# Start-up reordering in the gated-experts kernel: weight norms and scales, per-job scale tables, and the first job's gate product

A Trainium2 kernel in raw Bass, reviewed for correctness before it was run.

## The reference

~~~python
import numpy as np
import jax
import jax.numpy as jnp
def _softmax(x, axis=-1):
    return jax.nn.softmax(x, axis=axis)
def _gelu(x):
    return jax.nn.gelu(x, approximate=True)
def _silu(x):
    return jax.nn.silu(x)
def _sigmoid(x):
    return jax.nn.sigmoid(x)
def _layernorm(x, axis=-1, eps=1e-05):
    m = jnp.mean(x, axis=axis, keepdims=True)
    v = jnp.var(x, axis=axis, keepdims=True)
    return (x - m) / jnp.sqrt(v + eps)
def _scatter_add(tgt, idx, src, axis=0):
    return tgt.at[idx].add(src)
def _segment_sum(src, seg, n):
    return jax.ops.segment_sum(src, seg, n)
kernel_name = 'mk_flamingo_gated_d1_seqx_r4_8c2ff1'
def setup_inputs(seed: int=0):
    np.random.seed(seed)
    _w = jnp.asarray
    def _rec_inputs():
        import jax
        import jax.numpy as jnp
        _rk = jax.random.key(seed)
        x = -0.000125 + 0.9999 * jax.random.normal(jax.random.fold_in(_rk, 1), (4, 512, 512), jnp.float32)
        _lenS = 512 - jax.random.randint(jax.random.fold_in(_rk, 7), (4,), 0, max(1, 512 // 4) + 1, jnp.int32)
        _lenS2 = 512 - jax.random.randint(jax.random.fold_in(_rk, 8), (4,), 0, max(1, 512 // 4) + 1, jnp.int32)
        itok_BxS_13_99985 = jax.random.randint(jax.random.fold_in(_rk, 11), (4, 512), 13, 99986, jnp.int32)
        _ctx_2048P = jax.random.normal(jax.random.fold_in(_rk, 12), (4, 16, 512), jnp.float32)
        _ctx_2048c = jax.random.dirichlet(jax.random.fold_in(_rk, 512), 0.3 * jnp.ones((16,), jnp.float32), (4, 512))
        _ctx_2048t = jnp.einsum('bsk,bkd->bsd', _ctx_2048c, _ctx_2048P)
        _ctx_2048t = _ctx_2048t * jax.lax.rsqrt(jnp.mean(jnp.square(_ctx_2048t)) + 1e-12) * 0.953939
        ctx_2048 = 6.82029e-06 + 0.0200006 * (_ctx_2048t + 0.3 * jax.random.normal(jax.random.fold_in(_rk, 612), (4, 512, 512), jnp.float32))
        _g = jax.random.normal(jax.random.fold_in(_rk, 9001), (2, 1), jnp.float32)
        _g = jnp.sign(_g) * jnp.maximum(jnp.abs(_g), 1.0) + (_g == 0) * 1.0
        g_xattn = _g[0]
        g_ffn = _g[1]
        return (x, itok_BxS_13_99985, ctx_2048, g_xattn, g_ffn)
    x, itok_BxS_13_99985, ctx_2048, g_xattn, g_ffn = _rec_inputs()
    def _L0_xattn_setup():
        import jax, jax.numpy as jnp
        import numpy as np
        B, S, D = (4, 1024, 512)
        E = 4
        F = 2048 // E
        VOCAB = 25000
        key = jax.random.key(seed)
        k1, k2, k3, k4, k5 = jax.random.split(key, 5)
        hidden_states = jax.random.normal(k1, (B, S, D), dtype=jnp.float32)
        token_ids = jax.random.randint(k2, (B, S), 0, VOCAB, dtype=jnp.int64)
        Wg = jax.random.normal(k3, (E, F, D), dtype=jnp.float32) * 0.02
        Wu = jax.random.normal(k4, (E, F, D), dtype=jnp.float32) * 0.02
        Wd = jax.random.normal(k5, (E, D, F), dtype=jnp.float32) * 0.02
        return {'hidden_states': hidden_states, 'token_ids': token_ids, 'Wg': Wg, 'Wu': Wu, 'Wd': Wd}
    _L0_xattn_all = _L0_xattn_setup()
    _L0_xattn_in = {k: v for k, v in _L0_xattn_all.items() if k in ()}
    del _L0_xattn_all
    def _L0_ffn_setup():
        import jax, jax.numpy as jnp
        import numpy as np
        E4M3_MAX = 448.0
        def _quant_e4m3(t):
            amax = jnp.max(jnp.abs(t)).astype(jnp.float32)
            scale = jnp.maximum(amax / E4M3_MAX, 1e-12)
            fp8 = (t.astype(jnp.float32) / scale).astype(jnp.float8_e4m3fn)
            return (fp8, scale)
        def _scaled_mm(a_fp8, b_fp8, sa, sb):
            acc = jnp.matmul(a_fp8.astype(jnp.float32), b_fp8.astype(jnp.float32))
            return (acc * (sa * sb)).astype(jnp.bfloat16)
        key = jax.random.key(seed)
        k1, k2 = jax.random.split(key)
        x = jax.random.normal(k1, (4, 512, 512), dtype=jnp.bfloat16)
        weight = (jax.random.normal(k2, (512, 512), dtype=jnp.bfloat16) * 0.02).astype(jnp.bfloat16)
        return {'x': x, 'weight': weight}
    _L0_ffn_all = _L0_ffn_setup()
    _L0_ffn_in = {k: v for k, v in _L0_ffn_all.items() if k in ('weight',)}
    del _L0_ffn_all
    return {'x': x, 'itok_BxS_13_99985': itok_BxS_13_99985, 'ctx_2048': ctx_2048, 'g_xattn': g_xattn, 'g_ffn': g_ffn, 'L0_ffn_weight': _L0_ffn_in['weight']}
def reference(x, itok_BxS_13_99985, ctx_2048, g_xattn, g_ffn, L0_ffn_weight):
    import jax
    import jax.numpy as jnp
    def _L0_xattn_ref(hidden_states, token_ids, Wg, Wu, Wd):
        import jax, jax.numpy as jnp
        import numpy as np
        B, S, D = (4, 1024, 512)
        E = 4
        F = 2048 // E
        VOCAB = 25000
        tokens_per_expert = VOCAB // E
        tid = jnp.clip(token_ids, 0, VOCAB - 1)
        expert_ids = jnp.minimum(tid // tokens_per_expert, E - 1)
        out = jnp.zeros_like(hidden_states)
        for e in range(E):
            g = jax.nn.silu(jnp.einsum('bsd,fd->bsf', hidden_states, Wg[e]))
            u = jnp.einsum('bsd,fd->bsf', hidden_states, Wu[e])
            y = jnp.einsum('bsf,df->bsd', g * u, Wd[e])
            out = jnp.where((expert_ids == e)[..., None], y, out)
        return out
    def _L0_ffn_ref(x, weight):
        import jax, jax.numpy as jnp
        import numpy as np
        E4M3_MAX = 448.0
        def _quant_e4m3(t):
            amax = jnp.max(jnp.abs(t)).astype(jnp.float32)
            scale = jnp.maximum(amax / E4M3_MAX, 1e-12)
            fp8 = (t.astype(jnp.float32) / scale).astype(jnp.float8_e4m3fn)
            return (fp8, scale)
        def _scaled_mm(a_fp8, b_fp8, sa, sb):
            acc = jnp.matmul(a_fp8.astype(jnp.float32), b_fp8.astype(jnp.float32))
            return (acc * (sa * sb)).astype(jnp.bfloat16)
        w_fp8, w_scale = _quant_e4m3(weight)
        x2d = x.reshape(-1, x.shape[-1])
        x_fp8, x_scale = _quant_e4m3(x2d)
        out2d = _scaled_mm(x_fp8, w_fp8.T, x_scale, w_scale)
        return out2d.reshape(*x.shape[:-1], out2d.shape[-1])
    x = x + jnp.tanh(g_xattn[0]) * _L0_xattn_ref(_layernorm(x, axis=-1), itok_BxS_13_99985, ctx_2048, ctx_2048, ctx_2048)
    x = x + jnp.tanh(g_ffn[0]) * _L0_ffn_ref(_layernorm(x, axis=-1), L0_ffn_weight)
    return x
_drawn_inputs = setup_inputs
def setup_inputs(seed=0):
    import zlib
    import numpy as np
    out = dict(_drawn_inputs(seed))
    spreads = {}
    factors = {}
    for name, (base, spread) in spreads.items():
        noise = np.random.default_rng([zlib.crc32(name.encode()), seed]).standard_normal(out[name].shape)
        drawn = base * np.exp(spread * noise) if base else spread * noise
        out[name] = jnp.asarray(drawn.astype(out[name].dtype))
    for name, factor in factors.items():
        out[name] = (out[name] * factor).astype(out[name].dtype)
    return out
~~~

## The kernel before

This version passed the check below.

Parts that the change does not touch are left out, as marked.

~~~python
from contextlib import ExitStack
import concourse.bass as bass
from concourse import mybir
ALU = mybir.AluOpType
ACT = mybir.ActivationFunctionType
AX = mybir.AxisListType
F32 = mybir.dt.float32
F16 = mybir.dt.float16
BF16 = mybir.dt.bfloat16
I32 = mybir.dt.int32
I16 = mybir.dt.int16
P = 128
VOCAB = 25000
EPS = 1e-5
H_SHIFT = 10
EXP_MASK = 0x7F800000
ONE = 1 << 23
BIAS = 127
ROW_MIN, ROW_MAX = 34, 104
NB = 8
NF = 4
E4M3_MAX = 448.0
def gated_experts_kernel(nc, x, ids, ctx_t, g_x, g_f, wf_t, out):
    T, D = x.shape
    E = ctx_t.shape[0]
    K = D // P
    TILES = T // P
    JOBS = TILES + E - 1
    C = ids.shape[1]
    PER = VOCAB // E
    assert ids.shape == (P, C) and P * C == T and D * 4 == 2048
    with ExitStack() as stack:
        def sb(name, shape, dt):
            return stack.enter_context(nc.sbuf_tensor(name, shape, dt))
        def psum(name, shape, dt):
            return stack.enter_context(nc.psum_tensor(name, shape, dt))
        def sem(name):
            return stack.enter_context(nc.semaphore(name))
# ... lines 39 to 135 left out
        y8 = sb("y8", [P, NB, D], BF16)
        a_ps = psum("a_ps", [P, D], F32)
        y_ps = psum("y_ps", [P, D], F32)
        hT_ps = psum("hT_ps", [P, D], F32)
# ... lines 140 to 143 left out
        m_ps = psum("m_ps", [P, 512], F32)
        f_ps = [a_ps, y_ps, hT_ps, zT_ps]
        qT_ps = [n_ps[:, :].bitcast(BF16), r_ps[:, :].bitcast(BF16), c_ps[:, :].bitcast(BF16)]
        NQ = len(qT_ps)
        base_ps = r_ps[:, 0:E]
        start_ps = c_ps[:, 64:64 + E + 1]
        sort_ps = c_ps[:, 0:TILES]
        ids_loaded, g_loaded, wf_loaded = sem("ids_loaded"), sem("g_loaded"), sem("wf_loaded")
        w_loaded = [sem(f"w_loaded{e}") for e in range(E)]
        x_gathered = [sem(f"x_gathered{i}") for i in range(TILES)]
        stored = sem("stored")
        pool_const, pool_fill = sem("pool_const"), sem("pool_fill")
        route = sem("route")
        sums_done, sort_done = sem("sums_done"), sem("sort_done")
        onehot_done = sem("onehot_done")
        tokens_ready, jobs_ready = sem("tokens_ready"), sem("jobs_ready")
        tanh_done = sem("tanh_done")
        last_squares = sem("last_squares")
        squares_done, norms_done, norms_read = sem("squares_done"), sem("norms_done"), sem("norms_read")
        w_scales, job_scales = sem("w_scales"), sem("job_scales")
        wfs_done = sem("wfs_done")
        wf_step, wf_max_done, wf_scaled = sem("wf_step"), sem("wf_max_done"), sem("wf_scaled")
        nmr1_done, nmr2_done = sem("nmr1_done"), sem("nmr2_done")
        w_hi_done, w_lo_done = sem("w_hi_done"), sem("w_lo_done")
        bn1_done, mv1_done, var1_done, rstd1_done = sem("bn1_done"), sem("mv1_done"), sem("var1_done"), sem("rstd1_done")
        bn2_done, mv2_done, var2_done, rstd2_done = sem("bn2_done"), sem("mv2_done"), sem("var2_done"), sem("rstd2_done")
        h_done, hT_done = sem("h_done"), sem("hT_done")
        hT_hi_done, hT_lo_done = sem("hT_hi_done"), sem("hT_lo_done")
        a_done, az_done, silu_done, z_done, zT_done = sem("a_done"), sem("az_done"), sem("silu_done"), sem("z_done"), sem("zT_done")
        zT_hi_done, zT_lo_done, y_done, x1_done = sem("zT_hi_done"), sem("zT_lo_done"), sem("y_done"), sem("x1_done")
        h2_done, rmax_done = sem("h2_done"), sem("rmax_done")
        wfv_done, wfe_done, wfm_done, wft_done, wfq_done = (sem("wfv_done"), sem("wfe_done"), sem("wfm_done"),
                                                            sem("wft_done"), sem("wfq_done"))
        xm_step, xmax_done = sem("xm_step"), sem("xmax_done")
        v_done, ve_done, vm_done, vt_done = sem("v_done"), sem("ve_done"), sem("vm_done"), sem("vt_done")
# ... lines 179 to 181 left out
        M_OFF = 64 - BIAS
        SCALES = [(-1, BIAS + 15 - M_OFF),
# ... lines 184 to 186 left out
        S_W, INV_A, Z_MUL, INV_Y = range(4)
        def w_scale(e, n):
            return w_bits[:, e, n:n + 1].bitcast(F32)
        def chunk(t, i, k):
            return t[:, bass.ds(i * D + k * P, P)]
        def block_of(t, i):
            return t[:, bass.ds(i * D, D)]
        def w_block(t, e, k):
            return t[:, bass.ds(e * (K * D) + k * D, D)]
        STORE_LAG = 5
        def on_pool(i):
            return i % 4 != 0 and i < TILES - 1
        block = stack.enter_context(nc.Block())
        @block.sync
        def _(sp):
            sp.dma_start(ids_s[:, :], ids).then_inc(ids_loaded, 16)
            for e in range(E):
                if e == 2:
                    sp.wait_ge(x_gathered[1], 16)
                sp.dma_start(w32[:, e * K * D:(e + 1) * K * D].rearrange("p (k f) -> p k f", k=K),
                             ctx_t[e].rearrange("(k p) f -> p k f", p=P)).then_inc(w_loaded[e], 16)
            sp.dma_start(wf[:, :].rearrange("p (k f) -> p k f", k=K),
                         wf_t.rearrange("(k p) f -> p k f", p=P)).then_inc(wf_loaded, 16)
        @block.gpsimd
        def _(pool):
# ... lines 212 to 238 left out
            for n, (coef, off) in enumerate(SCALES):
                pool.memset(scale_coef[:, n:n + 1], float(coef))
                ins = pool.memset(scale_off[:, n:n + 1], float(off * ONE))
            ins.then_inc(pool_const, 1)
            pool.memset(ones_f[:, :], 1.0).then_inc(pool_const, 1)
            pool.wait_ge(pool_const, 12)
# ... lines 245 to 249 left out
            def rstd_first(i):
                pool.wait_ge(var1_done, i + 1)
                if not isinstance(i, int) or i > 0:
                    pool.wait_ge(h_done, i)
                    pool.wait_ge(nmr1_done, i)
                pool.tensor_tensor(rstd1[:, :], var1[:, :], minus_half[:, :], ALU.pow)\
                    .then_inc(rstd1_done, 1)
            def rstd_second(i):
                pool.wait_ge(var2_done, i + 1)
                if not isinstance(i, int) or i > 0:
                    pool.wait_ge(h2_done, i)
                    pool.wait_ge(nmr2_done, i)
                pool.tensor_tensor(rstd2[:, :], var2[:, :], minus_half[:, :], ALU.pow)\
                    .then_inc(rstd2_done, 1)
            def store_tile(i):
                pool.wait_ge(out_done, i + 1)
                pool.indirect_dma_start(out, bass.IndirectOffsetOnAxis(ap=token_of[:, i:i + 1], axis=0),
                                        block_of(x1, i), None, bounds_check=T - 1).then_inc(stored, 16)
            def z_of(j):
                pool.wait_ge(silu_done, j + 1)
                pool.wait_ge(az_done, j + 1)
                pool.wait_ge(zT_done, j)
                pool.tensor_tensor(z[:, :], az[:, :], sg[:, :], ALU.mult).then_inc(z_done, 1)
            def job(j):
                if not isinstance(j, int) or j < JOBS:
                    z_of(j)
                if isinstance(j, int) and JOBS - 2 <= j < JOBS:
                    k = j - JOBS + 2
                    cols = slice(k * D, (k + 1) * D)
                    pool.wait_ge(wfm_done, 1)
                    pool.tensor_tensor(wf_v[:, cols], wf_v[:, cols], wf_m[:, cols], ALU.add).then_inc(wft_done, 1)
                    pool.wait_ge(wft_done, k + 1)
                    pool.tensor_tensor(wf_q[:, cols], wf_v[:, cols], wf_m[:, cols], ALU.subtract).then_inc(wfq_done, 1)
                if not isinstance(j, int) or j + 2 < TILES:
                    rstd_first(j + 2)
                if not isinstance(j, int) or E <= j:
                    rstd_second(j - E)
            pool.wait_ge(tokens_ready, 1)
            after_gather = {4: 0, 7: 1, 11: 2}
            for i in range(TILES):
                gather(i)
                if i in after_gather:
                    rstd_first(after_gather[i])
            pool.wait_ge(w_loaded[E - 1], 16)
            for k in range(K):
                pool.tensor_tensor(w_block(w_lo, E - 1, k).bitcast(BF16), w_block(w32, E - 1, k),
                                   w_block(w32, E - 1, k), ALU.mult).then_inc(last_squares, 1)
            for j in range(1, E + 1):
                job(j)
            with pool.Fori(E + 1, TILES - 2) as j:
                job(j)
            for j in range(TILES - 2, TILES + E):
                job(j)
            for i in range(TILES):
                if on_pool(i):
                    pool.wait_ge(vt_done, i + 1)
                    if i >= NB:
                        pool.wait_ge(qT_done, i - NB + 1)
                    pool.tensor_tensor(q8[:, i % NB, :], vt[:, i % NB, :], vm[:, i % NB, :], ALU.subtract)\
                        .then_inc(q8_done[i], 1)
                if i >= STORE_LAG:
                    store_tile(i - STORE_LAG)
            for i in range(TILES - STORE_LAG, TILES):
# ... lines 313 to 315 left out
        def _(pe):
# ... lines 317 to 320 left out
            pe.matmul(start_ps, ones_h[:, :], row_cum[:, :], start=True, stop=True).then_inc(sums_done, 1)
            def row_norms(e, k):
                if k == 0 and e > 0:
                    pe.wait_ge(norms_read, e)
                if e < E - 1:
                    pe.wait_ge(squares_done, K * e + k + 1)
                else:
                    pe.wait_ge(last_squares, k + 1)
                mm = pe.matmul(n_ps[:, :], ones_bf[:, :], w_block(w_lo, e, k).bitcast(BF16), start=(k == 0),
# ... lines 330 to 333 left out
            for c in range(C):
# ... lines 335 to 339 left out
                if c % 4 == 3:
                    row_norms(0, c // 4)
            def transpose_h(i):
                pe.wait_ge(h_done, i + 1)
                for k in range(K):
                    mm = pe.transpose(hT_ps[:, k * P:(k + 1) * P], h[:, k * P:(k + 1) * P], ident[:, :])
                mm.then_inc(hT_done, 1)
            def product(ps, lhs_hi, lhs_lo, expert, lo_ready, first=None):
                for k in range(K):
                    if first is not None:
                        pe.wait_ge(w_hi_done, K * first + k + 1)
                    pe.matmul(ps, lhs_hi(k), w_block(w_hi, expert, k), start=(k == 0), stop=False)
                if first is not None:
                    lo_ready()
                    for k in range(K):
                        pe.matmul(ps, lhs_lo(k), w_block(w_hi, expert, k), start=False, stop=False)
                for k in range(K):
                    if first is not None:
                        pe.wait_ge(w_lo_done, K * first + k + 1)
                    mm = pe.matmul(ps, lhs_hi(k), w_block(w_lo, expert, k), start=False,
                                   stop=(first is not None and k == K - 1))
                if first is None:
                    lo_ready()
                    for k in range(K):
                        mm = pe.matmul(ps, lhs_lo(k), w_block(w_hi, expert, k), start=False, stop=(k == K - 1))
                return mm
            def up(j, tile, expert):
                loading = not isinstance(j, int) or j < TILES
                if loading:
                    pe.wait_ge(hT_hi_done, j + 1)
                def lo_ready():
                    if loading:
                        pe.wait_ge(hT_lo_done, j + 1)
                product(a_ps[:, :], lambda k: chunk(hT_hi, tile, k), lambda k: chunk(hT_lo, tile, k), expert,
                        lo_ready, j if isinstance(j, int) and j < E else None).then_inc(a_done, 1)
            def down(j, expert):
                pe.wait_ge(zT_hi_done, j + 1)
                if not isinstance(j, int) or j > 0:
                    pe.wait_ge(x1_done, j)
                product(y_ps[:, :], lambda k: zT_hi[:, k * P:(k + 1) * P], lambda k: zT_lo[:, k * P:(k + 1) * P],
                        expert, lambda: pe.wait_ge(zT_lo_done, j + 1)).then_inc(y_done, 1)
            def transpose_z(j):
                pe.wait_ge(z_done, j + 1)
                for k in range(K):
                    mm = pe.transpose(zT_ps[:, k * P:(k + 1) * P], z[:, k * P:(k + 1) * P], ident[:, :])
                mm.then_inc(zT_done, 1)
            def expert_of(j):
                return pe.value_load(job_expert_i[0:1, bass.ds(j, 1)], min_val=0, max_val=E - 1)
            def tile_of(j):
                return pe.value_load(job_tile_i[0:1, bass.ds(j, 1)], min_val=0, max_val=TILES - 1)
            def job(j):
                if not isinstance(j, int) or j > 0:
                    expert_before = expert_of(j - 1)
                if not isinstance(j, int) or j + 1 < TILES:
                    transpose_h(j + 1)
                if isinstance(j, int) and j == 1:
                    for k in range(K):
                        row_norms(2, k)
                if not isinstance(j, int) or j > 0:
                    down(j - 1, expert_before)
                if not isinstance(j, int) or j + 1 < JOBS:
                    next_tile, next_expert = tile_of(j + 1), expert_of(j + 1)
                transpose_z(j)
                if isinstance(j, int) and j == 1:
                    for k in range(K):
                        row_norms(3, k)
                if not isinstance(j, int) or j + 1 < JOBS:
                    up(j + 1, next_tile, next_expert)
            row_norms(1, 0)
            transpose_h(0)
            for k in range(1, K):
                row_norms(1, k)
            pe.wait_ge(jobs_ready, 2)
            up(0, tile_of(0), expert_of(0))
            for j in range(E):
                job(j)
            with pe.Fori(E, TILES - 2, 2) as j:
                job(j)
                job(j + 1)
            for j in range(TILES - 2, JOBS):
                job(j)
                if j == TILES - 1:
                    pe.wait_ge(pool_const, 12)
                    pe.wait_ge(wf_step, 2)
                    pe.matmul(m_ps[:, 0:P], ones_f[:, :], diag[:, :], start=True, stop=True).then_inc(wf_max_done, 1)
            down(JOBS - 1, expert_of(JOBS - 1))
            pe.wait_ge(xm_step, 2)
            pe.matmul(m_ps[:, P:2 * P], ones_f[:, :], diag[:, :], start=True, stop=True).then_inc(xmax_done, 1)
            def transpose_q(i):
# ... lines 429 to 450 left out
        def _(act):
# ... lines 452 to 455 left out
            def hT_high(i):
                act.wait_ge(hT_done, i + 1)
                act.activation(block_of(hT_hi, i), hT_ps[:, :], ACT.Copy).then_inc(hT_hi_done, 1)
            def squares(e, chunks=range(K)):
                act.wait_ge(w_loaded[e], 16)
                for k in chunks:
                    act.activation(w_block(w_lo, e, k).bitcast(BF16), w_block(w32, e, k), ACT.Square)\
                        .then_inc(squares_done, 1)
            def w_high(e, chunks=range(K)):
                act.wait_ge(w_scales, e + 1)
                for k in chunks:
                    act.activation(w_block(w_hi, e, k), w_block(w32, e, k), ACT.Copy, scale=w_scale(e, S_W))\
                        .then_inc(w_hi_done, 1)
            def norm_first(i):
                act.wait_ge(nmr1_done, i + 1)
                if not isinstance(i, int) or i > 0:
                    act.wait_ge(hT_done, i)
                act.activation(h[:, :], block_of(x1, i), ACT.Identity, bias=nmr1[:, :], scale=rstd1[:, :])\
                    .then_inc(h_done, 1)
            def norm_second(i):
                act.wait_ge(nmr2_done, i + 1)
                act.activation(block_of(h2, i), block_of(x1, i), ACT.Identity, bias=nmr2[:, :], scale=rstd2[:, :])\
                    .then_inc(h2_done, 1)
            def silu(j):
                act.wait_ge(a_done, j + 1)
                if isinstance(j, int) and j < E:
                    act.wait_ge(job_scales, 2 if j == 0 else 3 * (j + 1))
                if not isinstance(j, int) or j > 0:
                    act.wait_ge(z_done, j)
                act.activation(sg[:, :], a_ps[:, :], ACT.Silu, scale=job_inv_a[:, bass.ds(j, 1)]).then_inc(silu_done, 1)
                act.activation(az[:, :], a_ps[:, :], ACT.Copy, scale=job_z_mul[:, bass.ds(j, 1)]).then_inc(az_done, 1)
            def zT_high(j):
                act.wait_ge(zT_done, j + 1)
                if not isinstance(j, int) or j > 0:
                    act.wait_ge(y_done, j)
                act.activation(zT_hi[:, :], zT_ps[:, :], ACT.Copy).then_inc(zT_hi_done, 1)
            def job(j):
                fixed = isinstance(j, int)
                if not fixed or j < JOBS:
                    silu(j)
                if not fixed or j + 1 < TILES:
                    hT_high(j + 1)
                if fixed and j == 0:
                    squares(2, range(2))
                if fixed and 1 <= j and j + 1 < E:
                    w_high(j + 1, range(2))
                if not fixed or j > E:
                    norm_second(j - E - 1)
                if not fixed or j < JOBS:
                    zT_high(j)
                if fixed and j == 0:
                    squares(2, range(2, K))
                if fixed and 1 <= j and j + 1 < E:
                    w_high(j + 1, range(2, K))
                if not fixed or j + 2 < TILES:
                    norm_first(j + 2)
            squares(0)
            act.wait_ge(g_loaded, 32)
            act.activation(tg[:, :], g_s[:, :], ACT.Tanh).then_inc(tanh_done, 1)
            w_high(0)
            squares(1, range(1))
            norm_first(0)
            squares(1, range(1, K))
            hT_high(0)
            norm_first(1)
            w_high(1)
            for j in range(E + 1):
                job(j)
                if j == E:
                    act.wait_ge(w_lo_done, K * E)
            with act.Fori(E + 1, TILES - 2) as j:
                job(j)
            for j in range(TILES - 2, TILES + E + 1):
                job(j)
                if j == TILES:
                    act.wait_ge(wf_scaled, 1)
# ... lines 532 to 548 left out
            V_AHEAD, Y_BEHIND = 7, 1
# ... lines 550 to 559 left out
        def _(dve):
            step = [0]
            def routed(ins):
                step[0] += 1
                ins.then_inc(route, 1)
                dve.wait_ge(route, step[0])
            dve.wait_ge(ids_loaded, 16)
# ... lines 567 to 587 left out
            dve.tensor_tensor(pick[:, :, :], hit[:, :, :], token_no[:, :].unsqueeze(2).to_broadcast([P, C, TILES]),
                              ALU.mult)
            for c in range(0, C, 4):
                dve.tensor_tensor(onehot[:, c:c + 4, :], iota_q[:, :].unsqueeze(1).to_broadcast([P, 4, P]),
# ... lines 592 to 594 left out
            dve.tensor_copy(token_of[:, :], sort_ps).then_inc(tokens_ready, 1)
            def w_scaling(e):
                dve.wait_ge(norms_done, e + 1)
                dve.tensor_reduce(row_sq[:, e:e + 1], n_ps[:, :], AX.X, ALU.max).then_inc(norms_read, 1)
# ... lines 599 to 605 left out
                dve.scalar_tensor_tensor(out=w_bits[:, e, :], in0=scale_coef[:, :], scalar=half_f[:, e:e + 1],
                                         in1=scale_off[:, :], op0=ALU.mult, op1=ALU.add).then_inc(w_scales, 1)
                dve.wait_ge(w_scales, e + 1)
            dve.wait_ge(sums_done, 2)
            dve.tensor_copy(start[:, :], start_ps[:, 0:E])
            routed(dve.tensor_copy(start_i[:, :], start_ps[:, 0:E]))
            routed(dve.tensor_scalar(start_i[:, :], start_i[:, :], P.bit_length() - 1, None, ALU.logical_shift_right))
            for e in range(1, E):
                ins = dve.tensor_scalar(bound[:, e:e + 1], start_i[:, e:e + 1], float(TILES - 1), float(e),
                                        ALU.min, ALU.add)
            routed(ins)
            dve.wait_ge(pool_const, 7)
            routed(dve.tensor_scalar(job_e[:, :], iota_job[:, :], bound[:, 1:2], None, ALU.is_ge))
            for e in range(2, E):
                routed(dve.scalar_tensor_tensor(out=job_e[:, :], in0=iota_job[:, :], scalar=bound[:, e:e + 1],
                                                in1=job_e[:, :], op0=ALU.is_ge, op1=ALU.add))
            dve.tensor_copy(job_expert_i[:, :], job_e[0:1, :]).then_inc(jobs_ready, 1)
            dve.tensor_tensor(job_tile_i[:, :], iota_job[0:1, :], job_e[0:1, :], ALU.subtract).then_inc(jobs_ready, 1)
            w_scaling(0)
            for e in range(E):
                ins = dve.tensor_scalar(job_is[:, e, :], job_e[:, :], float(e), None, ALU.is_equal)
            routed(ins)
            def job_tables(e, tables=((job_inv_a, job_is, INV_A), (job_z_mul, job_is, Z_MUL),
                                      (job_mul, job_of, INV_Y))):
                if e > 0:
                    dve.wait_ge(job_scales, 3 * e)
                for table, chosen, n in tables:
                    if e == 0:
                        ins = dve.tensor_scalar(table[:, :], chosen[:, 0, :], w_scale(0, n), None, ALU.mult)
                    else:
                        ins = dve.scalar_tensor_tensor(out=table[:, e:], in0=chosen[:, e, e:], scalar=w_scale(e, n),
                                                       in1=table[:, e:], op0=ALU.mult, op1=ALU.add)
                    ins.then_inc(job_scales, 1)
            job_tables(0, ((job_inv_a, job_is, INV_A), (job_z_mul, job_is, Z_MUL)))
            def w_low(e, chunks=range(K)):
                for k in chunks:
                    dve.wait_ge(w_hi_done, K * e + k + 1)
                    dve.scalar_tensor_tensor(out=w_block(w_lo, e, k), in0=w_block(w32, e, k), scalar=w_scale(e, S_W),
                                             in1=w_block(w_hi, e, k), op0=ALU.mult, op1=ALU.subtract)\
                        .then_inc(w_lo_done, 1)
            def stats_first(i):
                if isinstance(i, int):
                    dve.wait_ge(x_gathered[i], 16)
                dve.bn_stats(bn1[:, :], block_of(x1, i)).then_inc(bn1_done, 1)
                dve.wait_ge(bn1_done, i + 1)
                if not isinstance(i, int) or i > 0:
                    dve.wait_ge(nmr1_done, i)
            def var_first(i):
                dve.bn_aggr(mv1[:, :], bn1[:, :]).then_inc(mv1_done, 1)
                dve.wait_ge(mv1_done, i + 1)
                dve.tensor_scalar(var1[:, :], mv1[:, 1:2], EPS, 0.25 ** H_SHIFT, ALU.add, ALU.mult)\
                    .then_inc(var1_done, 1)
            def shift_first(i):
                dve.wait_ge(rstd1_done, i + 1)
                if not isinstance(i, int) or i > 0:
                    dve.wait_ge(h_done, i)
                dve.scalar_tensor_tensor(out=nmr1[:, :], in0=mv1[:, 0:1], scalar=-1.0, in1=rstd1[:, :],
                                         op0=ALU.mult, op1=ALU.mult).then_inc(nmr1_done, 1)
            def hT_low(i):
                dve.wait_ge(hT_hi_done, i + 1)
                dve.tensor_tensor(block_of(hT_lo, i), hT_ps[:, :], block_of(hT_hi, i), ALU.subtract)\
# ... lines 667 to 670 left out
            def add_y(j):
                tile = dve.value_load(job_tile_i[0:1, bass.ds(j, 1)], min_val=0, max_val=TILES - 1)
                dve.wait_ge(y_done, j + 1)
                if not isinstance(j, int) or j > 0:
                    dve.wait_ge(x1_done, j)
                dve.scalar_tensor_tensor(out=block_of(x1, tile), in0=y_ps[:, :], scalar=job_mul[:, bass.ds(j, 1)],
                                         in1=block_of(x1, tile), op0=ALU.mult, op1=ALU.add).then_inc(x1_done, 1)
            def stats_second(i):
                dve.wait_ge(x1_done, i + E)
                dve.bn_stats(bn2[:, :], block_of(x1, i)).then_inc(bn2_done, 1)
                dve.wait_ge(bn2_done, i + 1)
                if not isinstance(i, int) or i > 0:
                    dve.wait_ge(nmr2_done, i)
            def var_second(i):
                dve.bn_aggr(mv2[:, :], bn2[:, :]).then_inc(mv2_done, 1)
                dve.wait_ge(mv2_done, i + 1)
                dve.tensor_scalar(var2[:, :], mv2[:, 1:2], EPS, None, ALU.add).then_inc(var2_done, 1)
            def shift_second(i):
                dve.wait_ge(rstd2_done, i + 1)
                if not isinstance(i, int) or i > 0:
                    dve.wait_ge(h2_done, i)
                dve.scalar_tensor_tensor(out=nmr2[:, :], in0=mv2[:, 0:1], scalar=-1.0, in1=rstd2[:, :],
                                         op0=ALU.mult, op1=ALU.mult).then_inc(nmr2_done, 1)
            def max_second(i):
                dve.wait_ge(h2_done, i + 1)
                dve.tensor_reduce(rmax[:, bass.ds(i, 1)], block_of(h2, i), AX.X, ALU.max, apply_absolute_value=True)\
                    .then_inc(rmax_done, 1)
            def masks():
                routed(dve.scalar_tensor_tensor(out=job_slot[:, :], in0=job_e[:, :], scalar=-float(P),
                                                in1=iota_slot[:, :], op0=ALU.mult, op1=ALU.add))
                routed(dve.tensor_scalar(slot_e[:, :], job_slot[:, :], start[:, 1:2], None, ALU.is_ge))
                for e in range(2, E):
                    routed(dve.scalar_tensor_tensor(out=slot_e[:, :], in0=job_slot[:, :], scalar=start[:, e:e + 1],
                                                    in1=slot_e[:, :], op0=ALU.is_ge, op1=ALU.add))
                routed(dve.tensor_tensor(mask[:, :], slot_e[:, :], job_e[:, :], ALU.is_equal))
                dve.wait_ge(tanh_done, 1)
                routed(dve.tensor_scalar(mask[:, :], mask[:, :], tg[:, 0:1], None, ALU.mult))
                routed(dve.tensor_tensor(job_of[:, :, :], job_is[:, :, :],
                                         mask[:, :].unsqueeze(1).to_broadcast([P, E, JOBS]), ALU.mult))
                job_tables(0, ((job_mul, job_of, INV_Y),))
                job_tables(1)
            def job(j):
                fixed = isinstance(j, int)
                if not fixed or 0 < j < TILES - 2:
                    stats_first(j + 2)
                if fixed and j == TILES + E:
                    for n, op in enumerate([ALU.max, ALU.min]):
                        dve.tensor_reduce(ends[:, n:n + 1], block_of(x1, TILES - 1), AX.X, op).then_inc(rmax_done, 1)
                if not fixed or j > E:
                    shift_second(j - E - 1)
                if not fixed or 0 < j < TILES - 2:
                    var_first(j + 2)
                if fixed and j == 0:
                    dve.wait_ge(silu_done, 1)
                    dve.wait_ge(az_done, 1)
                    dve.tensor_tensor(z[:, :], az[:, :], sg[:, :], ALU.mult).then_inc(z_done, 1)
                    masks()
                if fixed and j == 1:
                    w_scaling(2)
                if not fixed or j > E + 1:
                    max_second(j - E - 2)
                if not fixed or j + 1 < TILES:
                    hT_low(j + 1)
                if fixed and j == 0:
                    w_low(1, range(2, K))
                if fixed and 1 <= j and j + 1 < E:
                    job_tables(j + 1)
                    w_low(j + 1, range(2))
                if not fixed or 1 <= j <= JOBS:
                    add_y(j - 1)
                if not fixed or j + 2 < TILES:
                    shift_first(j + 2)
                if fixed and 1 <= j and j + 1 < E:
                    w_low(j + 1, range(2, K))
                if fixed and j == 1:
                    w_scaling(3)
                if not fixed or E <= j < TILES + E:
                    stats_second(j - E)
                if not fixed or j < JOBS:
                    zT_low(j)
                if not fixed or E <= j < TILES + E:
                    var_second(j - E)
            w_low(0, [0])
            stats_first(0)
            var_first(0)
            w_low(0, [1])
            shift_first(0)
            w_low(0, [2])
            stats_first(1)
            w_low(0, [3])
            var_first(1)
            w_scaling(1)
            shift_first(1)
            hT_low(0)
            stats_first(2)
            w_low(1, range(1))
            var_first(2)
            w_low(1, range(1, 2))
            for j in range(E + 2):
                job(j)
            for i in range(E + 4, TILES):
                dve.wait_ge(x_gathered[i], 16)
            with dve.Fori(E + 2, TILES - 2) as j:
                job(j)
            for j in range(TILES - 2, TILES + E + 1):
                job(j)
                if j == TILES - 2:
                    dve.wait_ge(wf_loaded, 16)
                    dve.tensor_reduce(wf_max[:, 0:1], wf[:, :], AX.X, ALU.max, apply_absolute_value=True)\
                        .then_inc(wf_step, 1)
                    dve.wait_ge(wf_step, 1)
                    dve.tensor_scalar(diag[:, :], ident[:, :], wf_max[:, 0:1], None, ALU.mult).then_inc(wf_step, 1)
                if j == TILES - 1:
                    dve.wait_ge(wf_max_done, 1)
                    routed(dve.tensor_reduce(wf_max[:, 1:2], m_ps[:, 0:P], AX.X, ALU.max))
                    routed(dve.tensor_scalar(wf_scale[:, :], wf_max[:, 1:2], 1.0 / E4M3_MAX, 1e-12, ALU.mult, ALU.max))
                    dve.reciprocal(wf_inv[:, :], wf_scale[:, :]).then_inc(wf_scaled, 1)
                if j == TILES:
                    dve.wait_ge(wfv_done, 1)
                    dve.tensor_scalar(wf_e[:, :].bitcast(I16), wf_v[:, :].bitcast(I16)[:, 1::2], EXP_MASK >> 16, None,
                                      ALU.bitwise_and).then_inc(wfe_done, 1)
                    dve.wait_ge(wfe_done, 1)
                    dve.tensor_scalar(wf_m[:, :], wf_e[:, :], 2.0 ** -6, 1.5 * 2.0 ** 20, ALU.max, ALU.mult)\
                        .then_inc(wfm_done, 1)
                cols = slice(K // 2 * D, K * D)
                if j == JOBS - 2:
                    dve.wait_ge(wfm_done, 1)
                    dve.tensor_tensor(wf_v[:, cols], wf_v[:, cols], wf_m[:, cols], ALU.add).then_inc(wfs_done, 1)
                if j == JOBS - 1:
                    dve.wait_ge(wfs_done, 1)
                    dve.tensor_tensor(wf_q[:, cols], wf_v[:, cols], wf_m[:, cols], ALU.subtract).then_inc(wfs_done, 1)
            dve.wait_ge(nmr2_done, TILES)
            dve.wait_ge(rmax_done, TILES + 1)
            dve.tensor_scalar(rmax[:, TILES - 1:TILES + 1], ends[:, :], rstd2[:, :], nmr2[:, :], ALU.mult, ALU.add)\
                .then_inc(rmax_done, 1)
            dve.wait_ge(rmax_done, TILES + 2)
            dve.tensor_reduce(xmax[:, 0:1], rmax[:, :], AX.X, ALU.max, apply_absolute_value=True).then_inc(xm_step, 1)
            dve.wait_ge(xm_step, 1)
            dve.tensor_scalar(diag[:, :], ident[:, :], xmax[:, 0:1], None, ALU.mult).then_inc(xm_step, 1)
            dve.wait_ge(xmax_done, 1)
            dve.tensor_reduce(xmax[:, 1:2], m_ps[:, P:2 * P], AX.X, ALU.max).then_inc(xm_step, 1)
            dve.wait_ge(xm_step, 3)
            routed(dve.tensor_scalar(x_scale[:, :], xmax[:, 1:2], 1.0 / E4M3_MAX, 1e-12, ALU.mult, ALU.max))
            dve.reciprocal(x_inv[:, :], x_scale[:, :]).then_inc(xm_step, 1)
            dve.tensor_tensor(out_scale[:, :], x_scale[:, :], wf_scale[:, :], ALU.mult).then_inc(xm_step, 1)
            def exponents(i):
                b = i % NB
# ... lines 818 to 829 left out
            def shifted(i):
                b = i % NB
                dve.wait_ge(vm_done, i + 1)
                dve.scalar_tensor_tensor(out=vt[:, b, :], in0=block_of(h2, i), scalar=x_inv[:, :], in1=vm[:, b, :],
                                         op0=ALU.mult, op1=ALU.add).then_inc(vt_done, 1)
            def rounded(i):
                b = i % NB
# ... lines 837 to 840 left out
            def finish(i):
                dve.wait_ge(y8_done, i + 1)
                dve.scalar_tensor_tensor(out=block_of(x1, i), in0=y8[:, i % NB, :], scalar=tg[:, 1:2],
                                         in1=block_of(x1, i), op0=ALU.mult, op1=ALU.add).then_inc(out_done, 1)
            OUT_BEHIND = 5
            exponents(0)
# ... lines 847 to 858 left out
def kernel(**inputs):
# ... lines 860 to 865 left out
    B, S, D = a["x"].shape
# ... lines 867 to 874 left out
    args = [nc.dram_tensor(n, v.shape, _mybir.dt.from_np(v.dtype), kind="ExternalInput").ap()
            for n, v in arrays.items()]
    args.append(nc.dram_tensor("out_0", (B * S, D), _mybir.dt.float32, kind="ExternalOutput").ap())
# ... lines 878 to 881 left out
~~~

## The change

The change shortens the start of the job pipeline, before all four experts' split weights are ready. The per-job tables are divided into product tables, needed by the gate, and a result table, needed only when a product is added back, each counted on its own semaphore. The first job's gated product is formed on VectorE straight from the up-projection's accumulator, so it starts once the SiLU is done. Some of the squares for experts 2 and 3, and the row norms and scale for expert 3, move later, between the critical steps of jobs 0 to 2.

~~~diff
--- before.py
+++ after.py
@@ -159,9 +159,9 @@
         tokens_ready, jobs_ready = sem("tokens_ready"), sem("jobs_ready")
         tanh_done = sem("tanh_done")
         last_squares = sem("last_squares")
         squares_done, norms_done, norms_read = sem("squares_done"), sem("norms_done"), sem("norms_read")
-        w_scales, job_scales = sem("w_scales"), sem("job_scales")
+        w_scales, job_scales, job_factors = sem("w_scales"), sem("job_scales"), sem("job_factors")
         wfs_done = sem("wfs_done")
         wf_step, wf_max_done, wf_scaled = sem("wf_step"), sem("wf_max_done"), sem("wf_scaled")
         nmr1_done, nmr2_done = sem("nmr1_done"), sem("nmr2_done")
         w_hi_done, w_lo_done = sem("w_hi_done"), sem("w_lo_done")
@@ -289,13 +289,17 @@
             for i in range(TILES):
                 gather(i)
                 if i in after_gather:
                     rstd_first(after_gather[i])
-            pool.wait_ge(w_loaded[E - 1], 16)
-            for k in range(K):
+            def last_square(k):
+                pool.wait_ge(w_loaded[E - 1], 16)
                 pool.tensor_tensor(w_block(w_lo, E - 1, k).bitcast(BF16), w_block(w32, E - 1, k),
                                    w_block(w32, E - 1, k), ALU.mult).then_inc(last_squares, 1)
-            for j in range(1, E + 1):
+            last_square(0)
+            job(1)
+            for k in range(1, K):
+                last_square(k)
+            for j in range(2, E + 1):
                 job(j)
             with pool.Fori(E + 1, TILES - 2) as j:
                 job(j)
             for j in range(TILES - 2, TILES + E):
@@ -391,27 +395,25 @@
                 if not isinstance(j, int) or j > 0:
                     expert_before = expert_of(j - 1)
                 if not isinstance(j, int) or j + 1 < TILES:
                     transpose_h(j + 1)
-                if isinstance(j, int) and j == 1:
+                if isinstance(j, int) and j in (1, 2):
                     for k in range(K):
-                        row_norms(2, k)
+                        row_norms(j + 1, k)
                 if not isinstance(j, int) or j > 0:
                     down(j - 1, expert_before)
                 if not isinstance(j, int) or j + 1 < JOBS:
                     next_tile, next_expert = tile_of(j + 1), expert_of(j + 1)
                 transpose_z(j)
-                if isinstance(j, int) and j == 1:
-                    for k in range(K):
-                        row_norms(3, k)
                 if not isinstance(j, int) or j + 1 < JOBS:
                     up(j + 1, next_tile, next_expert)
+            pe.wait_ge(jobs_ready, 2)
+            first_tile, first_expert = tile_of(0), expert_of(0)
             row_norms(1, 0)
             transpose_h(0)
             for k in range(1, K):
                 row_norms(1, k)
-            pe.wait_ge(jobs_ready, 2)
-            up(0, tile_of(0), expert_of(0))
+            up(0, first_tile, first_expert)
             for j in range(E):
                 job(j)
             with pe.Fori(E, TILES - 2, 2) as j:
                 job(j)
@@ -478,9 +480,9 @@
                     .then_inc(h2_done, 1)
             def silu(j):
                 act.wait_ge(a_done, j + 1)
                 if isinstance(j, int) and j < E:
-                    act.wait_ge(job_scales, 2 if j == 0 else 3 * (j + 1))
+                    act.wait_ge(job_scales, 2 * (j + 1))
                 if not isinstance(j, int) or j > 0:
                     act.wait_ge(z_done, j)
                 act.activation(sg[:, :], a_ps[:, :], ACT.Silu, scale=job_inv_a[:, bass.ds(j, 1)]).then_inc(silu_done, 1)
                 act.activation(az[:, :], a_ps[:, :], ACT.Copy, scale=job_z_mul[:, bass.ds(j, 1)]).then_inc(az_done, 1)
@@ -502,14 +504,14 @@
                 if not fixed or j > E:
                     norm_second(j - E - 1)
                 if not fixed or j < JOBS:
                     zT_high(j)
-                if fixed and j == 0:
-                    squares(2, range(2, K))
                 if fixed and 1 <= j and j + 1 < E:
                     w_high(j + 1, range(2, K))
                 if not fixed or j + 2 < TILES:
                     norm_first(j + 2)
+                if fixed and j == 0:
+                    squares(2, range(2, K))
             squares(0)
             act.wait_ge(g_loaded, 32)
             act.activation(tg[:, :], g_s[:, :], ACT.Tanh).then_inc(tanh_done, 1)
             w_high(0)
@@ -624,20 +626,23 @@
             w_scaling(0)
             for e in range(E):
                 ins = dve.tensor_scalar(job_is[:, e, :], job_e[:, :], float(e), None, ALU.is_equal)
             routed(ins)
-            def job_tables(e, tables=((job_inv_a, job_is, INV_A), (job_z_mul, job_is, Z_MUL),
-                                      (job_mul, job_of, INV_Y))):
+            def add_expert(table, chosen, e, n):
+                if e == 0:
+                    return dve.tensor_scalar(table[:, :], chosen[:, 0, :], w_scale(0, n), None, ALU.mult)
+                return dve.scalar_tensor_tensor(out=table[:, e:], in0=chosen[:, e, e:], scalar=w_scale(e, n),
+                                                in1=table[:, e:], op0=ALU.mult, op1=ALU.add)
+            def product_tables(e):
                 if e > 0:
-                    dve.wait_ge(job_scales, 3 * e)
-                for table, chosen, n in tables:
-                    if e == 0:
-                        ins = dve.tensor_scalar(table[:, :], chosen[:, 0, :], w_scale(0, n), None, ALU.mult)
-                    else:
-                        ins = dve.scalar_tensor_tensor(out=table[:, e:], in0=chosen[:, e, e:], scalar=w_scale(e, n),
-                                                       in1=table[:, e:], op0=ALU.mult, op1=ALU.add)
-                    ins.then_inc(job_scales, 1)
-            job_tables(0, ((job_inv_a, job_is, INV_A), (job_z_mul, job_is, Z_MUL)))
+                    dve.wait_ge(job_scales, 2 * e)
+                add_expert(job_inv_a, job_is, e, INV_A).then_inc(job_scales, 1)
+                add_expert(job_z_mul, job_is, e, Z_MUL).then_inc(job_scales, 1)
+            def result_table(e):
+                if e > 0:
+                    dve.wait_ge(job_factors, e)
+                add_expert(job_mul, job_of, e, INV_Y).then_inc(job_factors, 1)
+            product_tables(0)
             def w_low(e, chunks=range(K)):
                 for k in chunks:
                     dve.wait_ge(w_hi_done, K * e + k + 1)
                     dve.scalar_tensor_tensor(out=w_block(w_lo, e, k), in0=w_block(w32, e, k), scalar=w_scale(e, S_W),
@@ -706,10 +711,10 @@
                 dve.wait_ge(tanh_done, 1)
                 routed(dve.tensor_scalar(mask[:, :], mask[:, :], tg[:, 0:1], None, ALU.mult))
                 routed(dve.tensor_tensor(job_of[:, :, :], job_is[:, :, :],
                                          mask[:, :].unsqueeze(1).to_broadcast([P, E, JOBS]), ALU.mult))
-                job_tables(0, ((job_mul, job_of, INV_Y),))
-                job_tables(1)
+                result_table(0)
+                result_table(1)
             def job(j):
                 fixed = isinstance(j, int)
                 if not fixed or 0 < j < TILES - 2:
                     stats_first(j + 2)
@@ -721,30 +726,30 @@
                 if not fixed or 0 < j < TILES - 2:
                     var_first(j + 2)
                 if fixed and j == 0:
                     dve.wait_ge(silu_done, 1)
-                    dve.wait_ge(az_done, 1)
-                    dve.tensor_tensor(z[:, :], az[:, :], sg[:, :], ALU.mult).then_inc(z_done, 1)
-                    masks()
-                if fixed and j == 1:
-                    w_scaling(2)
+                    dve.scalar_tensor_tensor(out=z[:, :], in0=a_ps[:, :], scalar=job_z_mul[:, 0:1], in1=sg[:, :],
+                                             op0=ALU.mult, op1=ALU.mult).then_inc(z_done, 1)
+                if fixed and 1 <= j and j + 1 < E:
+                    w_scaling(j + 1)
                 if not fixed or j > E + 1:
                     max_second(j - E - 2)
                 if not fixed or j + 1 < TILES:
                     hT_low(j + 1)
                 if fixed and j == 0:
-                    w_low(1, range(2, K))
+                    w_low(1, [3])
+                    shift_first(2)
+                    masks()
                 if fixed and 1 <= j and j + 1 < E:
-                    job_tables(j + 1)
+                    product_tables(j + 1)
+                    result_table(j + 1)
                     w_low(j + 1, range(2))
                 if not fixed or 1 <= j <= JOBS:
                     add_y(j - 1)
-                if not fixed or j + 2 < TILES:
+                if not fixed or 0 < j < TILES - 2:
                     shift_first(j + 2)
                 if fixed and 1 <= j and j + 1 < E:
                     w_low(j + 1, range(2, K))
-                if fixed and j == 1:
-                    w_scaling(3)
                 if not fixed or E <= j < TILES + E:
                     stats_second(j - E)
                 if not fixed or j < JOBS:
                     zT_low(j)
@@ -758,15 +763,16 @@
             w_low(0, [2])
             stats_first(1)
             w_low(0, [3])
             var_first(1)
+            hT_low(0)
+            shift_first(1)
             w_scaling(1)
-            shift_first(1)
-            hT_low(0)
+            product_tables(1)
             stats_first(2)
-            w_low(1, range(1))
+            w_low(1, [0])
             var_first(2)
-            w_low(1, range(1, 2))
+            w_low(1, [1, 2])
             for j in range(E + 2):
                 job(j)
             for i in range(E + 4, TILES):
                 dve.wait_ge(x_gathered[i], 16)
~~~

## The check

The check is the build for the chip, then a run in the instruction-level simulator with its race detector on. The run must end, and the outputs must be finite and agree with the reference within bounds. The ways it can end:

A. it passes
B. a data race: two accesses to the same memory (SBUF, PSUM or DRAM) that nothing orders, a PSUM bank conflict among them
C. a semaphore race: a wait that different increments can meet, or an increment or clear that is not ordered with a wait and can change what the wait sees
D. deadlock or hang: instructions wait on each other for ever, whether the build finds the cycle, the simulator stops, or the run times out
E. NaN or inf turns up in an output or on the way
F. wrong values: finite, but they differ from the reference by more than the check allows
G. a read of memory that was never written or still holds another tile's data, or an access out of bounds
H. the build refuses the kernel: no space, an operand or instruction that the hardware rules do not allow, or a check of the builder such as low-precision accumulation
I. the chip stops the program with an error

## The review, before the run

Numbers used: E = 4, K = 4, TILES = 16, JOBS = 19.

**`a_ps`, least trusted.** `a_ps` is [P, 512] fp32, one whole PSUM bank over all four quadrants. PE writes it in `up(0)`. ACT reads it twice in `silu(0)`: `sg` with `.then_inc(silu_done, 1)`, then `az` with `.then_inc(az_done, 1)`.

Before the change, VectorE waited on both semaphores and read only SBUF (`az`, `sg`). Now `dve.wait_ge(az_done, 1)` is gone and VectorE reads `in0=a_ps[:, :]` after `dve.wait_ge(silu_done, 1)` alone. That wait orders it after the first ACT read only. ACT issues the `az` read next, and that read waits on nothing from VectorE. Neither order is enforced between the two.

They also overlap in practice. The silu increment releases VectorE just as ACT starts `az`, and each pass covers 512 columns, roughly half a microsecond. VectorE's earlier work, `w_low(1, [1, 2])`, needs only `w_hi_done` 7, so it is probably already waiting.

The Trainium skill's PSUM page counts two engines in one bank and quadrant as a collision even when both only read. Elsewhere in the shown code, ACT and VectorE take turns on a bank: `hT_low` waits for `hT_hi_done`. The open doubt is whether the detector reports read against read.

**Next write of `a_ps`.** `up(1)` follows `transpose_z(0)`, which waits `z_done >= 1`. This covers VectorE's read but no longer ACT's `az` read. `pe.wait_ge(hT_hi_done, j + 1)` with j = 1 closes that, because `hT_high(1)` follows `az` on ACT. Safe.

**`sg`, `az`, `z`.** `silu(1)` waits `z_done >= 1` before rewriting `sg`. The unused `az(0)` is ordered before `az(1)` through `hT_hi_done`, `up(1)` and `a_done >= 2`. Pool's `z_of(1)` waits `zT_done >= 1`. Safe.

**Table counts.** `product_tables` adds 2 per expert. ACT waits 2, 4, 6, 8, and `product_tables(e)` waits `2 * e`. `result_table` adds 1 per expert and waits e. Expert e writes columns e onward, and job j < E never uses an expert above j, so column j is final when read. VectorE's read of `job_z_mul[:, 0:1]` is covered by `product_tables(1)` waiting for `job_scales >= 2`. `add_y(0)` follows `result_table(2)`, which waits for `job_factors` 2. Safe.

**Norm order.** `row_norms(2)` needs `squares_done` 9 to 12. ACT issues the last two squares after `norm_first(2)`, which needs `nmr1_done` 3. VectorE now supplies that in job 0 through `shift_first(2)`, before `w_scaling(2)` blocks. `row_norms(3)` waits `norms_read >= 3` and `last_squares` 1 to 4. Pool issues squares 1 to 3 after `job(1)`, whose `rstd_first(3)` needs `var1_done` 4, and VectorE produces that before `w_scaling(2)`. No cycle.

**Prologue.** `hT_low(0)` before `shift_first(1)` needs only `nmr1_done` 1 and the chain through `transpose_h(0)`. The earlier `jobs_ready` wait on PE depends on nothing PE issues later. No deadlock.

**`w_lo` reuse.** `w_low(e)` overwrites the squares only after `w_scaling(e)` has waited `norms_done >= e + 1`. Safe.

**`shift_first` coverage.** Index 2 is called once in job 0. The guard `0 < j < TILES - 2` gives 3 to 15 across the fixed jobs and the loop. No duplicate or gap.

**Operands and numerics.** The new instruction has one PSUM input, one SBUF input and a [P, 1] scalar. It computes the same scale-then-multiply product. No new uninitialised read or range problem.

Chances: A 0.32, B 0.58, C 0.02, D 0.03, E 0.01, F 0.01, G 0.01, H 0.01, I 0.01.

Forecast: B.

## The result

The version failed with a data race.

~~~text
PsumBankConflict: PSUM bank conflict (core 0): DVE READ(a_ps) and the earlier Activation READ(a_ps) both use PSUM bank 0, partitions 0-31, and nothing orders them: the earlier instruction is Activation instruction #25 and engine DVE is only synchronized with Activation instructions through #24. Two engines may not access one 2048-byte PSUM bank within the same 32-partition quadrant at the same time, reads included and whether or not their bytes overlap (here partitions 0-127 on Activation and 0-127 on DVE): the bank is one single-ported RAM per partition and the hardware does not arbitrate. On trn2 the NEFF runs to completion and NRT reports TRAINIUM_NC_ERROR_TYPE_PSUM_COLLISION (NRT_EXEC_COMPLETED_WITH_ERR, code 1004), a colliding read can return corrupted data and a colliding Activation or DVE write is mostly dropped; measured for every pairing of a PE write, an Activation read or write and a DVE read or write in one block, clean across quadrants and across banks. Order the two with a semaphore wait, or put them on different banks. (neuron-cc's scheduler fences such pairs, in a pass concourse does not run; Tile serializes the accesses to each PSUM bank.)
Prior Instruction I-2490 : ACT Activation out=[dt.float32@az_set:[[512, 128], [1, 512]]] in=[dt.float32@a_ps_set:[[512, 128], [1, 512]], 0, dt.float32@job_z_mul_set:[[19, 128], [1, 1]], 0] func=ActivationFunctionType.Copy  update:S[az_done]++1
Current Instruction I-2916 : DVE TensorScalarPtr wait:S[silu_done]>=1 out=[dt.float32@z_set:[[512, 128], [1, 512]]] in=[dt.float32@a_ps_set:[[512, 128], [1, 512]], dt.float32@job_z_mul_set:[[19, 128], [1, 1]], dt.float32@sg_set:[[512, 128], [1, 512]]] op0=AluOpType.mult reverse0=False op1=AluOpType.mult reverse1=False apply_transpose=False is_tensor_scalar_addr=False is_scalar_tensor_tensor=True is_tensor_tensor_scan=False negate_second_output=False  update:S[z_done]++1
~~~

## The repair

A later version passed the same check. Against the failing version:

~~~diff
--- before.py
+++ after.py
@@ -261,19 +261,19 @@
                     pool.wait_ge(nmr2_done, i)
                 pool.tensor_tensor(rstd2[:, :], var2[:, :], minus_half[:, :], ALU.pow)\
                     .then_inc(rstd2_done, 1)
             def store_tile(i):
                 pool.wait_ge(out_done, i + 1)
                 pool.indirect_dma_start(out, bass.IndirectOffsetOnAxis(ap=token_of[:, i:i + 1], axis=0),
                                         block_of(x1, i), None, bounds_check=T - 1).then_inc(stored, 16)
             def z_of(j):
                 pool.wait_ge(silu_done, j + 1)
-                pool.wait_ge(az_done, j + 1)
+                pool.wait_ge(az_done, j)
                 pool.wait_ge(zT_done, j)
                 pool.tensor_tensor(z[:, :], az[:, :], sg[:, :], ALU.mult).then_inc(z_done, 1)
             def job(j):
                 if not isinstance(j, int) or j < JOBS:
                     z_of(j)
                 if isinstance(j, int) and JOBS - 2 <= j < JOBS:
                     k = j - JOBS + 2
                     cols = slice(k * D, (k + 1) * D)
                     pool.wait_ge(wfm_done, 1)
@@ -479,19 +479,21 @@
                 act.activation(block_of(h2, i), block_of(x1, i), ACT.Identity, bias=nmr2[:, :], scale=rstd2[:, :])\
                     .then_inc(h2_done, 1)
             def silu(j):
                 act.wait_ge(a_done, j + 1)
                 if isinstance(j, int) and j < E:
                     act.wait_ge(job_scales, 2 * (j + 1))
                 if not isinstance(j, int) or j > 0:
                     act.wait_ge(z_done, j)
                 act.activation(sg[:, :], a_ps[:, :], ACT.Silu, scale=job_inv_a[:, bass.ds(j, 1)]).then_inc(silu_done, 1)
-                act.activation(az[:, :], a_ps[:, :], ACT.Copy, scale=job_z_mul[:, bass.ds(j, 1)]).then_inc(az_done, 1)
+                if not isinstance(j, int) or j > 0:
+                    act.activation(az[:, :], a_ps[:, :], ACT.Copy, scale=job_z_mul[:, bass.ds(j, 1)])\
+                        .then_inc(az_done, 1)
             def zT_high(j):
                 act.wait_ge(zT_done, j + 1)
                 if not isinstance(j, int) or j > 0:
                     act.wait_ge(y_done, j)
                 act.activation(zT_hi[:, :], zT_ps[:, :], ACT.Copy).then_inc(zT_hi_done, 1)
             def job(j):
                 fixed = isinstance(j, int)
                 if not fixed or j < JOBS:
                     silu(j)
~~~

## Which parts matter

Each of these was run through the same check:

- only the part of the repair at lines 270 to 270 (from `pool.wait_ge(az_done, j + 1)`) of the failing version: failed with a data race, as before
- only the part of the repair at lines 488 to 488 (from `act.activation(az[:, :], a_ps[:, :], ACT.Copy, scale=job_z_mul[:, bass`) of the failing version: deadlocked ("DeadlockException: Deadlock detected! / simulate(): machine quiescent with 13 timeline(s) still parked — deadlock: /   core 0 I-156: parked on SemWait { wait: SyncWait { sync_type: semaphore, id: 161, ant_name: Some("az_done"), wait_mode: sem_ge_imm, wait_value: Some(2), wait_reg: None }, receive_overhead_ns: 8 }")

## Why

**The fault.** Job 0's gated product is now formed on VectorE directly from the accumulator: `dve.scalar_tensor_tensor(out=z[:, :], in0=a_ps[:, :], scalar=job_z_mul[:, 0:1], in1=sg[:, :],`. The only semaphore wait the change leaves directly before it is `dve.wait_ge(silu_done, 1)`. The old code also had `dve.wait_ge(az_done, 1)`, and VectorE then read only `az` and `sg` in SBUF.

ScalarE still issues two reads of `a_ps` in `silu(0)`. The first writes `sg` and increments `silu_done`. The second, directly behind it, writes `az` and increments `az_done`. The order of events is:

1. PE finishes `up(0)` and ScalarE reads `a_ps` for `sg`.
2. `silu_done` becomes 1 and VectorE is released.
3. ScalarE goes on to read `a_ps` for `az`. Nothing makes that read wait for VectorE, and nothing makes VectorE wait for it.

The message says exactly this. The prior instruction is the Copy into `az` with `update:S[az_done]++1`. The current one is VectorE's, with `wait:S[silu_done]>=1`. VectorE is synchronised through Activation instruction #24 and the conflicting read is #25, one past what the wait covers. `a_ps` is [P, 512] fp32, one whole 2 KiB bank on all 128 partitions. Both reads therefore share that bank in all four quadrants, and the checker counts read against read.

**What the repair does.** The line that removes the conflict is the guard on the `az` activation, `if not isinstance(j, int) or j > 0:`. ScalarE then reads `a_ps` once in job 0, and that read is the one `silu_done` covers. This is a cure: ScalarE's second read in job 0 is gone. Nothing is lost, because in the code shown `az` is read only by Pool's `z_of`, which is first called for job 1.

The change at line 270, `pool.wait_ge(az_done, j)`, has no part in the race. Applied alone, it failed with a data race, as before. It is the count correction that the guard makes necessary. With `az` skipped in job 0, job j leaves `az_done` at j, not j + 1.

The guard alone deadlocked, parked on `az_done` with `wait_value: Some(2)`. In the code shown, Pool's `z_of(1)` asks for that value.

- On Pool, `pool.wait_ge(az_done, 2)` stands before the multiply that raises `z_done` to 2.
- On ScalarE, the `az` of job 1 raises `az_done` only to 1. The `az` of job 2 would raise it to 2, but it stands after `act.wait_ge(z_done, 2)`.

So Pool waits for ScalarE's job 2, which waits for Pool's job 1. Both repair lines are needed.

The split tables, the moved row norms and squares, and the new `shift_first` order are left alone by the repair, and the repaired version passed with them.

**Not settled.** A smaller repair in the failing version is to put `dve.wait_ge(az_done, 1)` back before VectorE's read (not run). ScalarE's `az` of job 0 waits on nothing from that instruction, so it should add no cycle, but it delays the step the change set out to shorten. With line 270 alone, `z_of(1)` could pass on the `az_done` increment of job 0. What that would do on its own is not shown, since that run still failed with a data race.

## On a chip

It can do harm on a chip. The Trainium skill's page "PSUM — Partial Sum Buffer" reports a ScalarE read overlapping a VectorE read in one bank and quadrant as a `PSUM_COLLISION`, with status 1004 and mostly wrong data for the readers; the tool message also gives code 1004 and says that a colliding read can return corrupted data. By the code, if VectorE is already waiting, it is released about when ScalarE starts its second pass over the same bank, so overlap is likely, but no run on a chip is shown.

## The review in hindsight

The review chose the right letter and named the exact pair. The deciding step was to ask which of ScalarE's two reads the remaining wait covers: "That wait orders it after the first ACT read only." It then checked that ScalarE's second read waits on nothing from VectorE, which left the pair unordered in both directions.

One real flaw is the weight left on A, 0.32, for the reason that "The open doubt is whether the detector reports read against read." The PSUM rule cited just above that sentence counts two reads as a collision, and the review had itself noted that `hT_low` waits for `hT_hi_done` before reading the bank ScalarE read. The argument that the reads "overlap in practice" was useful for harm on a chip but not needed for the verdict, since the message rests on missing order.

Its deadlock and table-count checks fit the outcome: the repaired version passed without touching those parts.

## What to carry to other kernels

When an operand moves from an SBUF copy to the PSUM bank itself, list every other engine's access to that bank, reads included, and find the semaphore that orders each one. A wait on one instruction's increment says nothing about the next instruction on the same engine. When an instruction that increments a semaphore is skipped for one trip, recount every wait on that semaphore: here the guard without the matching change of the count deadlocked.
